# FP4 weight loading shifted by three bytes, and a shorter nibble decode

A Trainium2 kernel in raw Bass, reviewed for correctness before it was run.

## The reference

~~~python
import numpy as np
import jax
import jax.numpy as jnp
def _softmax(x, axis=-1):
    return jax.nn.softmax(x, axis=axis)
def _gelu(x):
    return jax.nn.gelu(x, approximate=True)
def _silu(x):
    return jax.nn.silu(x)
def _sigmoid(x):
    return jax.nn.sigmoid(x)
def _layernorm(x, axis=-1, eps=1e-05):
    m = jnp.mean(x, axis=axis, keepdims=True)
    v = jnp.var(x, axis=axis, keepdims=True)
    return (x - m) / jnp.sqrt(v + eps)
def _scatter_add(tgt, idx, src, axis=0):
    return tgt.at[idx].add(src)
def _segment_sum(src, seg, n):
    return jax.ops.segment_sum(src, seg, n)
kernel_name = 'mk_macaron_d1_jaxref_r8_4b6b0a'
def setup_inputs(seed: int=0):
    np.random.seed(seed)
    _w = jnp.asarray
    def _L0_attn_setup():
        import jax, jax.numpy as jnp
        import numpy as np
        import math
        D_MODEL = 256
        NUM_HEAD = 16
        HEAD_DIM = D_MODEL // NUM_HEAD
        def _trunc_normal(key, shape, std):
            return jax.random.truncated_normal(key, -3.0, 3.0, shape, dtype=jnp.float32) * std
        key = jax.random.key(seed)
        kx, kp, ko = jax.random.split(key, 3)
        b, s = (4, 256)
        x = jax.random.normal(kx, (b, s, D_MODEL), dtype=jnp.float32)
        sigma_p = math.sqrt(2.0 / (D_MODEL + 3 * D_MODEL))
        w_project = _trunc_normal(kp, (3 * D_MODEL, D_MODEL), sigma_p)
        sigma_o = math.sqrt(2.0 / (D_MODEL + D_MODEL))
        w_out = _trunc_normal(ko, (D_MODEL, D_MODEL), sigma_o)
        return {'x': x, 'w_project': w_project, 'w_out': w_out}
    _L0_attn_in = _L0_attn_setup()
    def _L0_ffn_setup():
        import jax, jax.numpy as jnp
        import numpy as np
        BLOCK_SIZE = 32
        HIDDEN_SIZE = 256
        MLP_DIM = 2048
        NVFP4_LUT = jnp.array([0.0, 0.5, 1.0, 1.5, 2.0, 3.0, 4.0, 6.0, 0.0, -0.5, -1.0, -1.5, -2.0, -3.0, -4.0, -6.0], dtype=jnp.float32)
        def dequant_nvfp4(W_packed, scales, block=BLOCK_SIZE):
            N = W_packed.shape[0]
            low = W_packed & 15
            high = W_packed >> 4 & 15
            idx = jnp.stack([low, high], axis=-1).reshape(N, -1)
            vals = NVFP4_LUT[idx]
            K = vals.shape[1]
            vals = vals.reshape(N, K // block, block) * scales[:, :, None]
            return vals.reshape(N, K)
        key = jax.random.key(seed)
        ks = jax.random.split(key, 7)
        x = jax.random.normal(ks[0], (4, 32, HIDDEN_SIZE), dtype=jnp.float32)
        gate_W_packed = jax.random.randint(ks[1], (MLP_DIM, HIDDEN_SIZE // 2), 0, 32, dtype=jnp.int32)
        gate_scales = jax.random.uniform(ks[2], (MLP_DIM, HIDDEN_SIZE // BLOCK_SIZE), dtype=jnp.float32) * 0.1 + 0.001
        up_W_packed = jax.random.randint(ks[3], (MLP_DIM, HIDDEN_SIZE // 2), 0, 32, dtype=jnp.int32)
        up_scales = jax.random.uniform(ks[4], (MLP_DIM, HIDDEN_SIZE // BLOCK_SIZE), dtype=jnp.float32) * 0.1 + 0.001
        down_W_packed = jax.random.randint(ks[5], (HIDDEN_SIZE, MLP_DIM // 2), 0, 32, dtype=jnp.int32)
        down_scales = jax.random.uniform(ks[6], (HIDDEN_SIZE, MLP_DIM // BLOCK_SIZE), dtype=jnp.float32) * 0.1 + 0.001
        return {'x': x, 'gate_W_packed': gate_W_packed, 'gate_scales': gate_scales, 'up_W_packed': up_W_packed, 'up_scales': up_scales, 'down_W_packed': down_W_packed, 'down_scales': down_scales}
    _L0_ffn_in = _L0_ffn_setup()
    _d = {'L0_attn_x': _L0_attn_in['x'], 'L0_attn_w_project': _L0_attn_in['w_project'], 'L0_attn_w_out': _L0_attn_in['w_out'], 'L0_ffn_gate_W_packed': _L0_ffn_in['gate_W_packed'], 'L0_ffn_gate_scales': _L0_ffn_in['gate_scales'], 'L0_ffn_up_W_packed': _L0_ffn_in['up_W_packed'], 'L0_ffn_up_scales': _L0_ffn_in['up_scales'], 'L0_ffn_down_W_packed': _L0_ffn_in['down_W_packed'], 'L0_ffn_down_scales': _L0_ffn_in['down_scales']}
    _x0 = _d['L0_attn_x']
    _d['L0_attn_x'] = jax.random.normal(jax.random.fold_in(jax.random.key(seed), 1), (1, 2048, 256), dtype=_x0.dtype)
    del _x0
    return _d
def reference(L0_attn_x, L0_attn_w_project, L0_attn_w_out, L0_ffn_gate_W_packed, L0_ffn_gate_scales, L0_ffn_up_W_packed, L0_ffn_up_scales, L0_ffn_down_W_packed, L0_ffn_down_scales):
    def _L0_attn_ref(x, w_project, w_out):
        import jax, jax.numpy as jnp
        import numpy as np
        import math
        D_MODEL = 256
        NUM_HEAD = 16
        HEAD_DIM = D_MODEL // NUM_HEAD
        def _trunc_normal(key, shape, std):
            return jax.random.truncated_normal(key, -3.0, 3.0, shape, dtype=jnp.float32) * std
        b, s, d = x.shape
        qkv = jnp.einsum('bsd,od->bso', x, w_project)
        qkv = qkv.reshape(b, s, 3, NUM_HEAD, HEAD_DIM)
        qkv = jnp.transpose(qkv, (2, 0, 3, 1, 4))
        q, k, v = (qkv[0], qkv[1], qkv[2])
        att = jnp.einsum('bhqd,bhkd->bhqk', q, k) / math.sqrt(HEAD_DIM)
        causal = jnp.triu(jnp.ones((s, s), dtype=bool), k=1)
        att = jnp.where(causal[None, None, :, :], jnp.float32(-1000000000.0), att)
        att = jax.nn.softmax(att, axis=-1)
        out = jnp.einsum('bhqk,bhkd->bhqd', att, v)
        out = jnp.transpose(out, (0, 2, 1, 3)).reshape(b, s, d)
        return jnp.einsum('bsd,od->bso', out, w_out)
    def _L0_ffn_ref(x, gate_W_packed, gate_scales, up_W_packed, up_scales, down_W_packed, down_scales):
        import jax, jax.numpy as jnp
        import numpy as np
        BLOCK_SIZE = 32
        HIDDEN_SIZE = 256
        MLP_DIM = 2048
        NVFP4_LUT = jnp.array([0.0, 0.5, 1.0, 1.5, 2.0, 3.0, 4.0, 6.0, 0.0, -0.5, -1.0, -1.5, -2.0, -3.0, -4.0, -6.0], dtype=jnp.float32)
        def dequant_nvfp4(W_packed, scales, block=BLOCK_SIZE):
            N = W_packed.shape[0]
            low = W_packed & 15
            high = W_packed >> 4 & 15
            idx = jnp.stack([low, high], axis=-1).reshape(N, -1)
            vals = NVFP4_LUT[idx]
            K = vals.shape[1]
            vals = vals.reshape(N, K // block, block) * scales[:, :, None]
            return vals.reshape(N, K)
        B, S, H = x.shape
        xt = x.reshape(B * S, H)
        Wg = dequant_nvfp4(gate_W_packed, gate_scales)
        Wu = dequant_nvfp4(up_W_packed, up_scales)
        Wd = dequant_nvfp4(down_W_packed, down_scales)
        gate = jnp.einsum('th,nh->tn', xt, Wg)
        up = jnp.einsum('th,nh->tn', xt, Wu)
        gelu = jnp.tanh(0.7978845608028654 * (gate + 0.044715 * gate ** 3)) * gate * 0.5 + gate * 0.5
        inter = gelu * up
        out = jnp.einsum('tn,hn->th', inter, Wd)
        return out.reshape(B, S, H)
    x = L0_attn_x
    x = x + 0.5 * _L0_ffn_ref(_layernorm(x, axis=-1), L0_ffn_gate_W_packed, L0_ffn_gate_scales, L0_ffn_up_W_packed, L0_ffn_up_scales, L0_ffn_down_W_packed, L0_ffn_down_scales)
    x = x + _L0_attn_ref(_layernorm(x, axis=-1), L0_attn_w_project, L0_attn_w_out)
    x = x + 0.5 * _L0_ffn_ref(_layernorm(x, axis=-1), L0_ffn_gate_W_packed, L0_ffn_gate_scales, L0_ffn_up_W_packed, L0_ffn_up_scales, L0_ffn_down_W_packed, L0_ffn_down_scales)
    return x
_drawn_inputs = setup_inputs
def setup_inputs(seed=0):
    import zlib
    import numpy as np
    out = dict(_drawn_inputs(seed))
    spreads = {}
    factors = {'L0_attn_w_project': 4.753, 'L0_attn_w_out': 4.92}
    for name, (base, spread) in spreads.items():
        noise = np.random.default_rng([zlib.crc32(name.encode()), seed]).standard_normal(out[name].shape)
        drawn = base * np.exp(spread * noise) if base else spread * noise
        out[name] = jnp.asarray(drawn.astype(out[name].dtype))
    for name, factor in factors.items():
        out[name] = (out[name] * factor).astype(out[name].dtype)
    return out
~~~

## The kernel before

This version passed the check below.

Parts that the change does not touch are left out, as marked.

~~~python
import concourse.bass as bass
from concourse import mybir
from contextlib import ExitStack
def macaron_block(nc, x, w_project, w_out, gate_packed, gate_scales, up_packed, up_scales,
                  down_packed, down_scales, out):
    f32, f16, i32 = mybir.dt.float32, mybir.dt.float16, mybir.dt.int32
    ALU, ACT, AX = mybir.AluOpType, mybir.ActivationFunctionType, mybir.AxisListType
    P = 128
    T, D = x.shape[1], x.shape[2]
    F = gate_packed.shape[0]
    BLK = D // gate_scales.shape[1]
    HEADS, HD = 16, D // 16
    TT = T // P
    CT = 512
    NCH = T // CT
    TPC = CT // P
    NT = F // P
    KT = D // P
    NJ = NT // 2
    EPS = 1e-5
    GH = 4
    NG = HEADS // GH
    NPAIR = HEADS // 2
    BIG = 30000.0
    MSCALE = 256.0
    MSCALE_PAIR = 0x5C005C00
    EXP_SCALE = float(HD) ** -0.5
    X_POW, W_POW, P_POW, V_POW = 11, 12, 14, 6
    I_POW = -8
    FP4_POW = 14
    ctx = ExitStack()
    with ctx:
        def sb(name, shape, dt):
            return ctx.enter_context(nc.sbuf_tensor(name, shape, dt))
        def sem(name):
            return ctx.enter_context(nc.semaphore(name))
        xres = sb("xres", [P, TT * D], f32)
        xT = [sb(f"xT{k}", [P, 2, KT, CT], f16) for k in range(2)]
        wg = sb("wg", [P, 2, KT, F], f16)
        wu = sb("wu", [P, 2, KT, F], f16)
        wd = sb("wd", [P, NT, 2 * D], f16)
        wp = sb("wp", [P, 2, KT, 3 * D], f16)
        wo = sb("wo", [P, KT, 2 * D], f16)
        v1 = sb("v1", [P, TT, HEADS, HD + 1], f32)
        ident = sb("ident", [P, P], f32)
        big_id = sb("big_id", [P, P // 2], f16)
        tri_a = sb("tri_a", [P, 2, P], f16)
        tri_b = sb("tri_b", [P, 2, P], f16)
        sg = sb("sg", [P, NT, D // BLK], f32)
        su = sb("su", [P, NT, D // BLK], f32)
        sd = sb("sd", [P, KT, F // BLK], f32)
        amax = sb("amax", [P, 5], f32)
        amax_top = sb("amax_top", [P, 1], f32)
# ... lines 54 to 71 left out
        recip = su[:, 4:8, :].rearrange("p a b -> p (a b)").rearrange("p (r k) -> p r k", r=2)
        m_split = sb("m_split", [P, 2, 2, 2, 8], f16)
        m_rows = sd[0:32, :, :].rearrange("r k b -> r (k b)").bitcast(f16).rearrange("r (g q) -> r g q", g=2)
        ident16 = sb("ident16", [P, P], f16)
        oT = sb("oT", [P, NG, CT], f32)
        qreg = [sb(f"qreg{k}", [P, NPAIR, CT], f16) for k in range(2)]
        kreg = sb("kreg", [P, NPAIR, T], f16)
        inter = sb("inter", [P, 2, NT, CT], f16)
        wreg = sb("wreg", [P, 8, CT], f32)
        p_ring = inter[:, :, :, :].rearrange("p s n t -> p (s n t)").bitcast(f32)\
            .rearrange("p (k a q) -> p k a q", k=8, a=2)
        att = inter[:, 1, 14:16, :].rearrange("p n t -> p (n t)").bitcast(f32).rearrange("p (r d) -> p r d", r=2)
        attT = inter[:, 0, 14:16, :].rearrange("p n t -> p (n t)")\
            .rearrange("p (r s k q) -> p r s k q", r=2, s=2, k=KT)
        kflat = kreg[:, :, :].rearrange("p a t -> p (a t)").bitcast(i32)
        gate_nat, up_nat, down_nat = (kflat[:, k * 2048:(k + 1) * 2048] for k in range(3))
        proj_nat = kflat[:, 6144:6144 + 1536].bitcast(f32)
        out_nat = kflat[:, 7680:8192].bitcast(f32)
        code_pair = [[oT[:, 2 * k + m, :].bitcast(i32) for m in range(2)] for k in range(2)]
        v_flat = v1[:, :, :, :].rearrange("p a h e -> p (a h e)")
        vals = [v_flat[:, 1024 * k:1024 * (k + 1)] for k in range(4)]
        gelu_ring = wreg[:, 0:3, :]
        prod_ring = wreg[:, 3:6, :]
        yn = wreg[:, 6:8, :].rearrange("p a b -> p (a b)").rearrange("p (n d) -> p n d", d=D)
        qk_flat = oT[:, :, :].bitcast(f16).rearrange("p a b -> p (a b)").rearrange("p (s m t) -> p s m t", s=2, m=4)
        qk_dram = nc.dram_tensor("qk_split", [2, 4, P, T], f16, kind="Internal").ap()
        ps = ctx.enter_context(nc.psum_tensor("ps", [P, 8 * 512], f32))
        def bank(b, n=512, at=0):
            return ps[:, 512 * b + at:512 * b + at + n]
        s_scales, s_down_in = sem("scales_in"), sem("down_packed_in")
        s_packed = [[sem(f"{m}_packed_in{q}") for q in range(4)] for m in ("gate", "up")]
        s_proj_in, s_out_in = sem("proj_in"), sem("w_out_in")
        s_x = [sem(f"x_in{k}") for k in range(NCH)]
        s_x_back = sem("x_in0_back")
        s_yn_first, s_xt_first, s_xh_first = sem("first_normalised"), sem("first_half_transposed"), sem("first_half_high")
        s_const = sem("constants")
        s_pool = sem("pool_step")
        s_dve = sem("dve_step")
        s_amax, s_amax_rows = sem("amax"), sem("amax_in_rows")
        s_amax_diag, s_amax_all = sem("amax_on_diagonal"), sem("amax_on_all_partitions")
# ... lines 112 to 132 left out
        NPIECE = 4
# ... lines 134 to 136 left out
        W_BANKS = 3
        GROUP_AT = (0, 0, 1, 1, 3, 4, 6, 6, 11, 12, 13, 13, 16, 18, 18, 21, 22, 24, 26, 26, 28, 29, 29, 31, 31, 31)
        DECODE_AT = (0, 0, 1, 3, 6, 10, 13, 14, 20, 23)
        OTHER_AT = {10: ("statistics", 0), 12: ("statistics", 1), 14: ("statistics", 2), 16: ("statistics", 3),
# ... lines 141 to 156 left out
        NGRP = NG * NCH
        MAIN = [("ffn", 1), ("ffn", 2), ("attention", 0), ("ffn", 3), ("attention", 1), ("ffn", 4), ("attention", 2),
                ("ffn", 5), ("attention", 3), ("ffn", 6), ("ffn", 7)]
        JOBS = [(0, "x"), (1, "x"), (0, "ffn"), (2, "x"), (1, "ffn"), (3, "x"), (2, "ffn"), (0, "attention"),
                (3, "ffn"), (1, "attention"), (2, "attention"), (3, "attention")]
        INPUT_JOB = [0, 1, 3, 5, 7, 9, 10, 11]
        SLOTTED = ("max", "rows", "o", "split", "project", "transpose", "qk", "v")
# ... lines 164 to 166 left out
        def the_order():
# ... lines 168 to 173 left out
            LAG = 0.35
            FFN_UNITS = 36
# ... lines 176 to 180 left out
            COST = {"rows": (0.1, 0.35), "o": (0.25, 1.0), "split": (0.3, 1.15), "project": (0.8, 1.2),
# ... lines 182 to 249 left out
            def ffn(cc):
# ... lines 251 to 256 left out
                if cc <= NCH:
                    project_in[:] = [("v", cc - 1, None), ("qk", cc - 1, 1), ("qk", cc - 1, 0), ("transpose", 2 * cc, None),
                                     ("statistics", 2 * cc, None)]
                for n in range(NT):
                    for kind in ("gate", "up"):
                        b = n % 2 + (0 if kind == "gate" else 2)
                        ready = (gelu_end if kind == "gate" else prod_end).get((cc, n - 2), bank_end[b])
                        run("full", 1.3, max(ready, end["transpose", INPUT_JOB[cc]]))
                        order.append((kind, cc, n, None))
                        if kind == "gate":
                            act = gelu_end[cc, n] = max(act, pe + LAG, inter_end.get((cc, n - 3), 0.0)) + 0.69
# ... lines 268 to 276 left out
                    if not asked and n >= 6 and not chain and len(project_in) < 4:
                        put(("statistics", job, None))
                        asked = True
                while project_in:
                    put(project_in.pop())
                act = max(act, prod_end[cc, NT - 1]) + 0.62
                pool = inter_end[cc, NT - 1] = max(pool, act) + 1.15
                if job is not None:
                    if not asked:
                        put(("statistics", job, None))
                    put(("transpose", job, None))
                for m in range(TPC):
                    for k in range(4):
                        ready = inter_end[cc, 4 * k + 3] if m == 0 else 0.0
                        run("full", 1.3, max(ready, gelu_end[cc, 14 + m] if m < 2 else prod_end[cc, 12 + m]))
                        order.append(("down", cc, (m, k), None))
                        if k == 3:
                            dve = bank_end[m] = max(dve, pe + LAG) + 1.0
                        fill_ffn()
            def pv():
# ... lines 297 to 300 left out
                run("columns", 0.03 + 4 * w / 2400, ready)
                order.append(("pv", pv_next, last, None))
                if last:
                    act = end["copy", n] = pv_in_bank = max(act, pe + LAG) + 0.62
                pv_next += 1
            def pace(now, place_now):
# ... lines 307 to 310 left out
                for n in range(now + 1, NGRP):
# ... lines 312 to 316 left out
                    due = max(due, rest / max(1, pairs + guests))
                return due
            def fill_attention(until, credit):
                while todo:
# ... lines 321 to 326 left out
                    else:
                        break
                return credit
            def attention(c):
                nonlocal pe, act, solo, ring
# ... lines 332 to 334 left out
                for n in range(NG * c, NG * c + NG):
# ... lines 336 to 339 left out
                    for t in range(first_step[n], last_step):
                        j = steps[t][3]
                        w = CT - max(0, P * (j - TPC * c))
                        for hp in range(2):
# ... lines 344 to 346 left out
                            exp_end.append(act)
                            order.append(("scores", t, hp, None))
                            if hp == 1 and pv_next < t:
                                pv()
# ... lines 351 to 353 left out
                for kind, q in (("o", 0), ("o", 1), ("split", 0), ("o", 2), ("split", 1), ("project", 0), ("o", 3),
                                ("split", 2), ("project", 1), ("split", 3), ("project", 2), ("project", 3)):
                    chain.append((kind, TPC * c + q, None))
                chain.reverse()
            for kind, k in MAIN:
                (ffn if kind == "ffn" else attention)(k)
            return order
        order = the_order()
        slots = [(kind, n, u, at) for kind, n, u, at in order if kind in SLOTTED]
        written = {(kind, n): k + 1 for k, (kind, n, _, _) in enumerate(slots) if kind != "max"}
        def in_two(kind, at):
            return kind == "max" and at not in ((4, 5), (6, 7))
        freed_at, place, reads, latest = [], {}, 0, {}
        for kind, n, u, at in slots:
            freed_at.append(max(latest.get(b, 0) for b in at))
            for k, b in enumerate(at):
                latest[b] = reads + (k + 1 if in_two(kind, at) else 1)
            reads += 2 if in_two(kind, at) else 1
            if kind != "max":
                place[kind, n] = reads
        before, seen = [], {"pairs": 0, "groups": 0, "downs": TPC, "slots": 0, "low": 0, "projected": 0}
        for kind, n, u, at in order:
            before.append(dict(seen))
            if kind == "scores":
                seen["pairs"] += 1
            elif kind == "pv" and u:
                seen["groups"] += 1
            elif kind == "down" and u[1] == 3:
                seen["downs"] += 1
            elif kind in SLOTTED:
                seen["slots"] += 1
                if 4 in at:
                    seen["low"] = sum(2 if in_two(x[0], x[3]) else 1 for x in slots[:seen["slots"]])
                if kind == "project":
                    seen["projected"] = seen["slots"]
        def load_packed(queue, m, q):
            dst, src = ((gate_nat, gate_packed), (up_nat, up_packed))[m]
            queue.dma_start(dst[:, 512 * q:512 * q + 512],
                            src.rearrange("(q p r) c -> q p (r c)", p=P, r=TPC)[q]).then_inc(s_packed[m][q], 16)
        def load_scales(queue, dst, src):
            queue.dma_start(dst[:, :, :].rearrange("p (q r) b -> p q (r b)", r=TPC),
                            src.rearrange("(q p r) b -> p q (r b)", p=P, r=TPC)).then_inc(s_scales, 16)
        def load_x(queue, c, tiles, landed):
            queue.dma_start(xres[:, TPC * D * c + D * tiles.start:TPC * D * c + D * tiles.stop]
                            .rearrange("p (n d) -> p n d", d=D),
                            x[0, CT * c + P * tiles.start:CT * c + P * tiles.stop, :]
                            .rearrange("(n p) d -> p n d", p=P)).then_inc(landed, 16)
        ones_row = half_sum[0:3, 0, 0:P]
        @block.sync
        def _(sp):
            load_scales(sp, sg, gate_scales)
            load_packed(sp, 0, 0)
            load_x(sp, 0, slice(2, TPC), s_x_back)
            for q in range(1, NPIECE):
                load_packed(sp, 0, q)
            sp.dma_start(down_nat.rearrange("p (k c) -> p k c", k=KT),
                         down_packed.rearrange("(k p) c -> p k c", p=P)).then_inc(s_down_in, 16)
            sp.dma_start(proj_nat.rearrange("p (m d) -> p m d", d=D),
                         w_project.rearrange("(m p) d -> p m d", p=P)).then_inc(s_proj_in, 16)
            sp.dma_start(out_nat.rearrange("p (m d) -> p m d", d=D),
                         w_out.rearrange("(m p) d -> p m d", p=P)).then_inc(s_out_in, 16)
            for k in range(1, NCH):
                load_x(sp, k, slice(0, TPC), s_x[k])
            def stack_source(c, m0, half, part):
                return qk_dram[part, m0:m0 + 2, :, CT * c:CT * (c + 1)]\
                    .rearrange("m (p a d) t -> a d (m p) t", a=2, d=HD)[half]
            def spread(c):
                cols = slice(CT * c, CT * (c + 1))
                sp.wait_ge(s_slot_read, place["qk", c])
                sp.dma_start(qk_dram[:, :, :, cols].rearrange("s m p t -> p s m t"), qk_flat).then_inc(s_qk_out, 16)
                if c == 0:
                    sp.wait_ge(s_ones, 6)
                sp.wait_ge(s_qk_out, 16 * (c + 1))
                for half in range(2):
                    for row in range(3):
                        r = 64 * half + HD * row
                        sp.dma_start(kreg[r:r + HD, :, cols],
                                     stack_source(c, 2, half, (0, 0, 1)[row])).then_inc(s_kstack[c], 16)
                if c >= 2:
                    sp.wait_ge(s_score, 2 * first_step[NG * (c - 1)])
                for half in range(2):
                    for row in range(3):
                        r = 64 * half + HD * row
                        sp.dma_start(qreg[c % 2][r:r + HD, :, :],
                                     stack_source(c, 0, half, (0, 1, 0)[row])).then_inc(s_qstack[c], 16)
            def load_maxima(n):
                c, g = n // NG, n % NG
                sp.wait_ge(s_slot_read, place["rows", n])
                for a in range(2):
                    r = 64 * a + 3 * HD
                    dst = qreg[c % 2][r:r + 2, 2 * g:2 * g + 2, :].rearrange("r a t -> r (a t)")
                    sp.dma_start(dst.rearrange("r (k q) -> r k q", q=P),
                                 m_rows[16 * a:16 * a + 16, n % 2, :]).then_inc(s_mdma[n % 2], 16)
            def store(c):
                sp.wait_ge(s_resid, 1 + TPC * (NCH + c + 1))
                sp.dma_start(out[0, CT * c:CT * (c + 1), :].rearrange("(n p) d -> p n d", p=P),
                             xres[:, TPC * D * c:TPC * D * (c + 1)].rearrange("p (n d) -> p n d", d=D))\
                  .then_inc(s_store, 16)
            for kind, n, u, at in order:
                if kind == "v":
                    spread(n)
                elif kind == "rows":
                    load_maxima(n)
                elif kind == "down" and n >= NCH and u == (TPC - 1, 3):
                    store(n - NCH)
            sp.wait_ge(s_store, 16 * NCH)
        def normalise(pool, own, job, chunk):
            pool.wait_ge(s_stats, job + 1)
            own(pool.tensor_scalar(neg_mean[:, :], mv[:, :, 0], -1.0, None, ALU.mult))
            own(pool.tensor_scalar(rstd[:, :], mv[:, :, 1], EPS, 2.0 ** (-2 * X_POW), ALU.add, ALU.mult))
            own(pool.tensor_tensor(rstd[:, :], rstd[:, :], minus_half[:, :], ALU.pow))
            if not job:
                pool.sem_inc(s_rstd, 1)
                return
            if job < 3:
                pool.wait_ge(s_xt, job)
            else:
                pool.wait_ge(s_slot, written["transpose", job - 1])
            for n in range(TPC):
                last = pool.tensor_scalar(yn[:, n, :], xres[:, D * (TPC * chunk + n):D * (TPC * chunk + n + 1)],
                                          neg_mean[:, n:n + 1], rstd[:, n:n + 1], ALU.add, ALU.mult)
            last.then_inc(s_yn, 1)
        @block.gpsimd
        def _(pool):
            step = [0]
            def own(ins):
                ins.then_inc(s_pool, 1)
                step[0] += 1
                pool.wait_ge(s_pool, step[0])
            own(pool.memset(ones_row, 1.0))
            own(pool.memset(ident[:, :], 0.0))
            pool.affine_select(out=ident[:, :], in_=ident[:, :], compare_op=ALU.not_equal, fill=1.0,
                               base=0, pattern=[[-1, P]], channel_multiplier=1).then_inc(s_const, 1)
            own(pool.memset(minus_half[:, :], -0.5))
            own(pool.memset(ident16[:, :], 0.0))
            own(pool.affine_select(out=ident16[:, :], in_=ident16[:, :], compare_op=ALU.not_equal, fill=1.0,
                                   base=0, pattern=[[-1, P]], channel_multiplier=1))
            pool.wait_ge(s_scales, 48)
            def decoded(n):
                m, q = pieces[n]
                pool.wait_ge(s_code, n + 1)
                if n >= 4:
                    pool.wait_ge(s_wt, 2 * (n - 4) + 2)
                rows = 4 if m < 2 else KT
                codes = [c.bitcast(f16).rearrange("p (r j two) -> p r j two", r=rows, two=2)[:, :, :, 1]
                         for c in code_pair[n % 2]]
                scales = (sg[:, 4 * q:4 * q + 4, :], su[:, 4 * q:4 * q + 4, :], sd[:, :, 16 * q:16 * q + 16])[m]
                for k in range(2):
                    dst = vals[n % 4].rearrange("p (r k j) -> p r k j", r=rows, k=2)[:, :, k, :]\
                        .rearrange("p r (b e) -> p r b e", e=BLK // 2)
                    last = pool.tensor_tensor(
                        dst, codes[k].rearrange("p r (b e) -> p r b e", e=BLK // 2),
                        scales.unsqueeze(3).to_broadcast(list(dst.shape)), ALU.mult)
                last.then_inc(s_vals, 1)
            decoded(0)
            normalise(pool, own, 0, 0)
            decoded(1)
            for kind, n in first:
                if kind == "decode":
                    decoded(n)
                elif kind == "up":
                    pool.wait_ge(s_ihigh, n + 1)
                    pool.tensor_tensor(inter[:, 1, n, :], prod_ring[:, n % 3, :], inter[:, 0, n, :],
                                       ALU.subtract).then_inc(s_inter, 1)
                elif kind == "normalise":
                    normalise(pool, own, n, JOBS[n][0])
            pool.wait_ge(s_wt, len(groups))
            H = P // 2
            v_half, k_quarter = TT * HEADS * (HD + 1) // 2, NPAIR * T // 2 // 4
            def constants(k):
                if k < 2:
                    pool.memset(v_flat[:, v_half * k:v_half * k + v_half], 1.0).then_inc(s_ones, 1)
                elif k < 6:
                    pool.memset(kflat[:, k_quarter * (k - 2):k_quarter * (k - 1)], MSCALE_PAIR).then_inc(s_ones, 1)
                    if k == 5:
                        pool.memset(tri_a[:, :, :], -BIG)
                        pool.memset(tri_b[:, :, :], -BIG)
                        own(pool.memset(big_id[:, :], 0.0))
                elif k < 8:
                    a = k - 6
# ... lines 534 to 544 left out
            for (kind, n, u, at), had in zip(order, before):
                if kind == "statistics":
                    normalise(pool, own, n, JOBS[n][0])
                elif kind == "up":
                    k = n * NT + u
# ... lines 550 to 556 left out
        def w_bank(k):
            return bank(4 + k % W_BANKS)
        def group_banks(k):
            kind, j = groups[k]
            src = w_bank(k).rearrange("p (k n) -> p k n", k=KT)
            if kind in ("gate", "up", "proj"):
                w = {"gate": wg, "up": wu, "proj": wp}[kind]
                return src, [w[:, s, :, 256 * j:256 * j + 256] for s in range(2)]
            w, a = (wd, 2 * j) if kind == "down" else (wo, 0)
            return src, [w[:, a:a + 2, D * s:D * s + D] for s in range(2)]
        MATRIX = ("gate", "up", "down", "proj", "out")
        def factor(k):
            m = MATRIX.index(groups[k][0])
            return mul_w[:, m:m + 1]
        def down_bank(n):
            return bank(n)
        HALF = CT // 2
        XT_BANKS = [bank(6 + h).rearrange("p (k t) -> p k t", k=KT) for h in range(2)]
# ... lines 575 to 583 left out
        def _(act):
# ... lines 585 to 592 left out
            def weights_high(k):
                src, (high, _) = group_banks(k)
                act.wait_ge(s_wt, k + 1)
                act.wait_ge(s_scaled, 1 if groups[k][0] in MATRIX[:3] else 2)
                act.activation(high, src, ACT.Copy, scale=factor(k)).then_inc(s_wh, 1)
            def x_high_half(half):
                act.activation(xT[0][:, 0, :, HALF * half:HALF * half + HALF], XT_BANKS[half], ACT.Copy)\
                   .then_inc(s_xh if half else s_xh_first, 1)
            def first_chunk():
                for kind, n in first:
                    if kind == "gate":
# ... lines 604 to 607 left out
                        if n >= 2:
                            high(0, n - 2)
                    elif kind == "weights":
                        weights_high(n)
                high(0, NT - 2)
                high(0, NT - 1)
                act.wait_ge(s_xt, 2)
                x_high_half(0)
                x_high_half(1)
            def high(cc, n, projected=0):
                k = cc * NT + n
                act.wait_ge(s_prod, k + 2)
# ... lines 620 to 632 left out
            for (kind, n, u, at), had in zip(order, before):
# ... lines 634 to 647 left out
                elif kind == "gate":
# ... lines 649 to 653 left out
                    if u:
                        high(n, u - 1, had["projected"])
                elif kind == "up" and u == NT - 1:
                    high(n, u, had["projected"])
                elif kind == "transpose":
                    act.wait_ge(s_slot, slot + 1)
                    act.activation(xT[JOBS[n][1] == "ffn"][:, 0, :, :],
                                   ps[:, 512 * at[0]:512 * at[0] + 1024].rearrange("p (k t) -> p k t", k=KT),
                                   ACT.Copy).then_inc(s_xh, 1)
                elif kind == "qk":
                    if n and u == 0:
                        act.wait_ge(s_qk_out, 16 * n)
                        if n >= 2:
                            act.wait_ge(s_slot, written["o", TPC * (n - 2) + TPC - 1])
                    act.wait_ge(s_slot, slot + 1)
                    act.activation(qk_flat[:, 0, 2 * u:2 * u + 2, :],
                                   ps[:, 512 * at[0]:512 * at[0] + 1024].rearrange("p (m t) -> p m t", m=2),
                                   ACT.Copy, scale=s_qk[:, 0:1]).then_inc(s_qkh, 1)
                slot += kind in SLOTTED
        @block.vector
        def _(dve):
            step = [0]
            def own(ins):
                ins.then_inc(s_dve, 1)
                step[0] += 1
                dve.wait_ge(s_dve, step[0])
            dve.sem_inc(s_prod, 1)
            dve.sem_inc(s_resid, 1)
            dve.wait_ge(s_scales, 48)
            for k, s in enumerate((sg, su, sd)):
                last = dve.tensor_reduce(amax[:, k:k + 1], s[:, :, :].rearrange("p a b -> p (a b)"), AX.X,
                                         ALU.max, apply_absolute_value=True)
            last.then_inc(s_amax, 1)
            def statistics(chunk, n):
                dve.bn_stats(stats[:, n, :], xres[:, bass.ds(chunk * (TPC * D) + n * D, D)]).then_inc(s_dve, 1)
            def aggregate():
                for n in range(TPC):
                    last = dve.bn_aggr(mv[:, n, :], stats[:, n, :])
                last.then_inc(s_stats, 1)
            def weights_low(k):
                src, (high, low) = group_banks(k)
                dve.wait_ge(s_wh, k + 1)
                dve.scalar_tensor_tensor(out=low, in0=src, scalar=factor(k), in1=high, op0=ALU.mult,
                                         op1=ALU.subtract).then_inc(s_wl, 1)
            def decode(n):
                m, q = pieces[n]
                if m < 2:
                    dve.wait_ge(s_packed[m][q], 16)
                elif q == 0:
                    dve.wait_ge(s_down_in, 16)
                nat = (gate_nat, up_nat, down_nat)[m]
                if m < 2:
                    w = nat[:, 512 * q:512 * q + 512]
                else:
                    w = nat.rearrange("p (k c) -> p k c", k=KT)[:, :, 256 * q:256 * q + 256]
                def like(t):
                    return t if m < 2 else t.rearrange("p (k c) -> p k c", k=KT)
                if n >= 2:
                    dve.wait_ge(s_vals, n - 1)
                for k in range(2):
                    dve.tensor_scalar(like(code_pair[n % 2][k]), w, 28 - 4 * k, 3, ALU.logical_shift_left,
                                      ALU.arith_shift_right).then_inc(s_dve, 1)
                for k in range(2):
                    step[0] += 1
                    dve.wait_ge(s_dve, step[0])
                    c = code_pair[n % 2][k]
                    last = dve.tensor_scalar(c, c, -0x72000000, None, ALU.bitwise_and)
                last.then_inc(s_code, 1)
            def amax_on_diagonal(turn, count):
                dve.wait_ge(s_amax_rows, turn)
                own(dve.tensor_reduce(amax_top[0:count, :], bank(7, P)[0:count, :], AX.X, ALU.max))
                dve.tensor_tensor(amax_diag[0:count, 0:count], ident[0:count, 0:count],
                                  amax_top[0:count, 0:1].to_broadcast([count, count]), ALU.mult)\
                   .then_inc(s_amax_diag, 1)
            def powers(turn, cols, power):
                dve.wait_ge(s_amax_all, turn)
                r, i = pow_r[:, cols], pow_i[:, cols]
                own(dve.tensor_scalar(r, bank(7, cols.stop - cols.start, P), 2.0 ** -60, None, ALU.max))
                own(dve.tensor_scalar(r.bitcast(i32), r.bitcast(i32), 0x7F800000, None, ALU.bitwise_and))
                own(dve.tensor_scalar(i.bitcast(i32), r.bitcast(i32), -1.0, float(254 << 23), ALU.mult, ALU.add))
                own(dve.tensor_scalar(mul_w[:, cols], i, 2.0 ** power, None, ALU.mult))
            decode(0)
            dve.wait_ge(s_const, 1)
            amax_on_diagonal(1, 3)
            dve.wait_ge(s_x[0], 16)
            for n in range(TPC):
                if n == 2:
                    dve.wait_ge(s_x_back, 16)
                statistics(0, n)
            step[0] += TPC
            dve.wait_ge(s_dve, step[0])
            aggregate()
            powers(1, slice(0, 3), W_POW + FP4_POW)
            dve.sem_inc(s_scaled, 1)
            dve.wait_ge(s_rstd, 1)
            for n in range(TPC):
                dve.tensor_scalar(yn[:, n, :], xres[:, D * n:D * n + D], neg_mean[:, n:n + 1],
                                  rstd[:, n:n + 1], ALU.add, ALU.mult).then_inc(s_yn_first if n < TPC - 1 else s_yn, 1)
            dve.tensor_scalar(kappa[:, :], pow_i[:, 0:1], 2.0 ** (I_POW - X_POW - W_POW), None, ALU.mult)
            dve.tensor_scalar(gelu_in[:, :], pow_r[:, 0:1], 2.0 ** (-X_POW - W_POW), None, ALU.mult)
            def x_low_half(half):
                t = slice(HALF * half, HALF * half + HALF)
                last = dve.tensor_tensor(xT[0][:, 1, :, t], XT_BANKS[half], xT[0][:, 0, :, t], ALU.subtract)
# ... lines 757 to 764 left out
            weights_low(1)
            own(dve.tensor_scalar(tmp1[:, :], pow_r[:, 0:1], pow_r[:, 1:2], 0.5 * 2.0 ** (-I_POW - W_POW),
                                  ALU.mult, ALU.mult))
            own(dve.tensor_scalar(s_down[:, :], tmp1[:, :], pow_r[:, 2:3], None, ALU.mult))
            def projections_amax():
                dve.wait_ge(s_proj_in, 16)
# ... lines 771 to 774 left out
            def projections_powers():
                powers(2, slice(3, 5), P_POW)
                dve.tensor_scalar(s_qk[:, :], pow_r[:, 3:4], 2.0 ** (-X_POW - P_POW), None, ALU.mult)
                dve.tensor_scalar(s_out[:, :], pow_r[:, 3:4], pow_r[:, 4:5], 2.0 ** (-V_POW - P_POW),
                                  ALU.mult, ALU.mult).then_inc(s_scaled, 1)
# ... lines 780 to 787 left out
            def residual(cc, n):
                k, row = cc * TPC + n, D * (TPC * (cc % NCH) + n)
                dve.wait_ge(s_down_done, k + 2)
                dst = xres[:, row:row + D]
                dve.scalar_tensor_tensor(out=half_sum[:, n % 2, :], in0=down_bank(n)[:, D:2 * D],
                                         scalar=s_down[:, 0:1], in1=dst, op0=ALU.mult, op1=ALU.add).then_inc(s_half, 1)
                dve.wait_ge(s_half, k + 1)
                dve.scalar_tensor_tensor(out=dst, in0=down_bank(n)[:, 0:D], scalar=s_down[:, 0:1],
                                         in1=half_sum[:, n % 2, :], op0=ALU.mult, op1=ALU.add).then_inc(s_resid, 1)
            def first_chunk():
                for kind, n in first:
# ... lines 799 to 804 left out
                    elif kind == "statistics":
# ... lines 806 to 808 left out
                        statistics(1, n)
                        step[0] += 1
                        if n == TPC - 1:
                            dve.wait_ge(s_dve, step[0])
                            aggregate()
                    elif kind == "widest":
# ... lines 815 to 830 left out
            def maxima(kind, n, unit, at, had):
                c, r = n // NG, n % 2
                if kind == "statistics":
# ... lines 834 to 839 left out
                    for k in range(TPC):
                        statistics(chunk, k)
                    step[0] += TPC
                    dve.wait_ge(s_dve, step[0])
                    aggregate()
                    return
                if kind == "negate":
                    dve.wait_ge(s_slot_read, read[0])
                    m = m_part[:, r, 0, :]
                    if c:
                        m = m_all[:, r, :]
                        own(dve.tensor_reduce(m, m_part[:, r, 0:c + 1, :].rearrange("p j k -> p k j"), AX.X, ALU.max))
                    m = m.rearrange("p (a k) -> p a k", a=2)
                    own(dve.tensor_scalar(m_split[:, r, :, 0, :], m, -1.0 / MSCALE, None, ALU.mult))
                    dve.scalar_tensor_tensor(out=m_split[:, r, :, 1, :], in0=m, scalar=-1.0 / MSCALE,
                                             in1=m_split[:, r, :, 0, :], op0=ALU.mult,
# ... lines 856 to 890 left out
                elif kind == "v":
# ... lines 892 to 894 left out
                    dve.tensor_scalar(heads, ps[:, 512 * at[0]:512 * at[0] + 1024].rearrange("p (k e) -> p k e", e=HD),
                                      2.0 ** (V_POW - X_POW - P_POW), None, ALU.mult).then_inc(s_slot_read, 1)
                elif kind == "rows":
                    if n >= 2:
# ... lines 899 to 921 left out
        def _(pe):
# ... lines 923 to 953 left out
            def transpose_x(n):
# ... lines 955 to 957 left out
                return last
            def three_passes(dst, w, cols, buf=0):
                for kt in range(KT):
                    pe.matmul(dst, w[:, 0, kt, cols], xT[buf][:, 0, kt, :], start=(kt == 0), stop=False)
# ... lines 962 to 1040 left out
            def planned(kind, n, unit, at, had):
# ... lines 1042 to 1100 left out
                slot[0] += 1
            def masked(dst, tri):
                for u in range(2):
                    for a in range(2):
# ... lines 1105 to 1125 left out
            def weighted_values(t, had):
                n, c, g, j = steps[t]
                q0 = max(0, P * (j - TPC * c))
                if j == 0:
                    if n:
                        pe.wait_ge(s_o, n)
                    pe.wait_ge(s_slot_read, had["low"])
                    pe.wait_ge(s_slot_read, place["v", c])
                for h in range(GH):
# ... lines 1135 to 1157 left out
_INS = ["L0_attn_x", "L0_attn_w_project", "L0_attn_w_out", "L0_ffn_gate_W_packed", "L0_ffn_gate_scales",
        "L0_ffn_up_W_packed", "L0_ffn_up_scales", "L0_ffn_down_W_packed", "L0_ffn_down_scales"]
def kernel(**inputs):
# ... lines 1161 to 1166 left out
    for name in _INS:
        a = _np.ascontiguousarray(inputs[name])
        arrays[f"in_{name}"] = a
        args.append(nc.dram_tensor(f"in_{name}", a.shape, _mybir.dt.from_np(a.dtype), kind="ExternalInput").ap())
    shape = inputs["L0_attn_x"].shape
    args.append(nc.dram_tensor("out_x", shape, _mybir.dt.float32, kind="ExternalOutput").ap())
# ... lines 1173 to 1176 left out
~~~

## The change

Each packed FP4 code is an int32 whose useful byte is the lowest one, and the decode wants its nibbles at the top of the word. The load now views DRAM and SBUF as bytes and starts three bytes early, so every SBUF word arrives as the code shifted left by 24. The high nibble then needs one two-operation VectorE instruction and the low nibble two, so a piece takes three instructions instead of four. The first word of each matrix has no preceding bytes, so GpSimd zeroes it and a short separate DMA fills partition 0.

~~~diff
--- before.py
+++ after.py
@@ -2,9 +2,9 @@
 from concourse import mybir
 from contextlib import ExitStack
 def macaron_block(nc, x, w_project, w_out, gate_packed, gate_scales, up_packed, up_scales,
                   down_packed, down_scales, out):
-    f32, f16, i32 = mybir.dt.float32, mybir.dt.float16, mybir.dt.int32
+    f32, f16, i32, u8 = mybir.dt.float32, mybir.dt.float16, mybir.dt.int32, mybir.dt.uint8
     ALU, ACT, AX = mybir.AluOpType, mybir.ActivationFunctionType, mybir.AxisListType
     P = 128
     T, D = x.shape[1], x.shape[2]
     F = gate_packed.shape[0]
@@ -387,10 +387,18 @@
                 if kind == "project":
                     seen["projected"] = seen["slots"]
         def load_packed(queue, m, q):
             dst, src = ((gate_nat, gate_packed), (up_nat, up_packed))[m]
-            queue.dma_start(dst[:, 512 * q:512 * q + 512],
-                            src.rearrange("(q p r) c -> q p (r c)", p=P, r=TPC)[q]).then_inc(s_packed[m][q], 16)
+            load_low_bytes_on_top(queue, dst[:, 512 * q:512 * q + 512], src, q, s_packed[m][q])
+        def load_low_bytes_on_top(queue, dst, src, q, landed):
+            row = 4 * dst.shape[1]
+            to, flat = dst.bitcast(u8), src.rearrange("n c -> (n c)").bitcast(u8)
+            if q:
+                queue.dma_start(to, flat[P * row * q - 3:P * row * (q + 1) - 3].rearrange("(p b) -> p b", b=row))                     .then_inc(landed, 16)
+                return
+            queue.dma_start(to[1:P, :], flat[row - 3:P * row - 3].rearrange("(p b) -> p b", b=row))                 .then_inc(landed, 16)
+            queue.wait_ge(s_pool, 1)
+            queue.dma_start(to[0:1, 3:row], flat[0:row - 3].rearrange("(p b) -> p b", p=1)).then_inc(landed, 16)
         def load_scales(queue, dst, src):
             queue.dma_start(dst[:, :, :].rearrange("p (q r) b -> p q (r b)", r=TPC),
                             src.rearrange("(q p r) b -> p q (r b)", p=P, r=TPC)).then_inc(s_scales, 16)
         def load_x(queue, c, tiles, landed):
@@ -405,10 +413,10 @@
             load_packed(sp, 0, 0)
             load_x(sp, 0, slice(2, TPC), s_x_back)
             for q in range(1, NPIECE):
                 load_packed(sp, 0, q)
-            sp.dma_start(down_nat.rearrange("p (k c) -> p k c", k=KT),
-                         down_packed.rearrange("(k p) c -> p k c", p=P)).then_inc(s_down_in, 16)
+            for k in range(KT):
+                load_low_bytes_on_top(sp, down_nat[:, 1024 * k:1024 * k + 1024], down_packed, k, s_down_in)
             sp.dma_start(proj_nat.rearrange("p (m d) -> p m d", d=D),
                          w_project.rearrange("(m p) d -> p m d", p=P)).then_inc(s_proj_in, 16)
             sp.dma_start(out_nat.rearrange("p (m d) -> p m d", d=D),
                          w_out.rearrange("(m p) d -> p m d", p=P)).then_inc(s_out_in, 16)
@@ -479,8 +487,9 @@
             def own(ins):
                 ins.then_inc(s_pool, 1)
                 step[0] += 1
                 pool.wait_ge(s_pool, step[0])
+            own(pool.memset(kflat[0:1, 0:6144].rearrange("p (m c) -> p m c", m=3)[:, :, 0:1], 0))
             own(pool.memset(ones_row, 1.0))
             own(pool.memset(ident[:, :], 0.0))
             pool.affine_select(out=ident[:, :], in_=ident[:, :], compare_op=ALU.not_equal, fill=1.0,
                                base=0, pattern=[[-1, P]], channel_multiplier=1).then_inc(s_const, 1)
@@ -697,11 +706,11 @@
                                          op1=ALU.subtract).then_inc(s_wl, 1)
             def decode(n):
                 m, q = pieces[n]
                 if m < 2:
-                    dve.wait_ge(s_packed[m][q], 16)
+                    dve.wait_ge(s_packed[m][q], 16 if q else 32)
                 elif q == 0:
-                    dve.wait_ge(s_down_in, 16)
+                    dve.wait_ge(s_down_in, 48)
                 nat = (gate_nat, up_nat, down_nat)[m]
                 if m < 2:
                     w = nat[:, 512 * q:512 * q + 512]
                 else:
@@ -709,16 +718,14 @@
                 def like(t):
                     return t if m < 2 else t.rearrange("p (k c) -> p k c", k=KT)
                 if n >= 2:
                     dve.wait_ge(s_vals, n - 1)
-                for k in range(2):
-                    dve.tensor_scalar(like(code_pair[n % 2][k]), w, 28 - 4 * k, 3, ALU.logical_shift_left,
-                                      ALU.arith_shift_right).then_inc(s_dve, 1)
-                for k in range(2):
-                    step[0] += 1
-                    dve.wait_ge(s_dve, step[0])
-                    c = code_pair[n % 2][k]
-                    last = dve.tensor_scalar(c, c, -0x72000000, None, ALU.bitwise_and)
+                low, high = code_pair[n % 2]
+                own(dve.tensor_scalar(like(low), w, 4, 3, ALU.logical_shift_left, ALU.arith_shift_right))
+                dve.tensor_scalar(low, low, -0x72000000, None, ALU.bitwise_and).then_inc(s_dve, 1)
+                last = dve.tensor_scalar(like(high), w, 3, -0x72000000, ALU.arith_shift_right, ALU.bitwise_and)
+                step[0] += 1
+                dve.wait_ge(s_dve, step[0])
                 last.then_inc(s_code, 1)
             def amax_on_diagonal(turn, count):
                 dve.wait_ge(s_amax_rows, turn)
                 own(dve.tensor_reduce(amax_top[0:count, :], bank(7, P)[0:count, :], AX.X, ALU.max))
~~~

## The check

The check is the build for the chip, then a run in the instruction-level simulator with its race detector on. The run must end, and the outputs must be finite and agree with the reference within bounds. The ways it can end:

A. it passes
B. a data race: two accesses to the same memory (SBUF, PSUM or DRAM) that nothing orders, a PSUM bank conflict among them
C. a semaphore race: a wait that different increments can meet, or an increment or clear that is not ordered with a wait and can change what the wait sees
D. deadlock or hang: instructions wait on each other for ever, whether the build finds the cycle, the simulator stops, or the run times out
E. NaN or inf turns up in an output or on the way
F. wrong values: finite, but they differ from the reference by more than the check allows
G. a read of memory that was never written or still holds another tile's data, or an access out of bounds
H. the build refuses the kernel: no space, an operand or instruction that the hardware rules do not allow, or a check of the builder such as low-precision accumulation
I. the chip stops the program with an error

## The review, before the run

**Byte layout.** Destination byte j of a partition receives flat byte `j - 3` of that partition's range. Word w therefore holds bytes 1–3 of the previous code, with byte 0 of its own code on top.
- Gate and up: `row = 4 * 512 = 2048` bytes. The old `(q p r) c` layout put partition p of piece q at flat byte (128q + p)·2048, which is the same place.
- Down: `row = 4096`, and the old `(k p) c` layout put it at (128k + p)·4096, also the same.
- For q = 0, partitions 1..127 take `flat[row - 3:P * row - 3]`, exactly 127 rows. Partition 0 takes `flat[0:row - 3]` into `to[0:1, 3:row]`, with `row - 3` bytes on each side.
- For q ≥ 1, the slice starts at `P * row * q - 3` and ends three bytes short of the next piece. Nothing runs out of bounds.

**Uninitialised bytes.** Only bytes 0–2 of word 0 on partition 0 have no source. The memset view over `kflat[0:1, 0:6144]` with `m=3` hits words 0, 2048 and 4096. Those are the first words of `gate_nat`, `up_nat` and `down_nat`, so the three gaps are covered.

**Memset against DMA.** The memset writes four bytes, and the partition-0 DMA rewrites the fourth. `queue.wait_ge(s_pool, 1)` stands between them, and the memset is GpSimd's first `own`, so it makes the first increment of `s_pool`. The DMA issued before that wait touches partitions 1..127 only. VectorE is ordered after the memset through the DMA's semaphore. Pieces after q = 0 on the same queue also follow the wait.

**Counts.** `s_packed[m][0]` gets 16 + 16 and is awaited at 32; the others get 16 and are awaited at 16. `s_down_in` gets 32 for k = 0 and 16 for k = 1, and is awaited at 48. Every wait asks for the full total, so it does not matter which DMA lands first. The DMA engines page of the Trainium skill says only the full count means all data has landed.

**`s_pool`.** GpSimd's private step count moves with the extra `own`, and only GpSimd increments it in the code shown. Hidden code with an absolute wait on it would be one step early. None appears: `ones_row` and `ident` are published through `s_const`.

**Deadlock.** GpSimd's memset waits for nothing. SP and the other loading queue wait only for it, so there is no cycle.

**Decode arithmetic.** With w' = code·2^24, the low path `(w' << 4) >> 3` equals the old `(w << 28) >> 3`. The high path `w' >> 3` equals the old `(w << 24) >> 3`. The mask 0x8E000000 keeps bits 31 and 27–25 in both, so stray lower bytes cannot matter. Shifts and AND both work on raw bits, as the scalar-operand page of the skill describes. The old code already used this negative mask and `arith_shift_right` as a second operation.

**VectorE ordering.** `own` separates the low shift from its in-place AND. The high path reads `w` and writes the other buffer. There are two `s_dve` increments and two steps, as before. `s_code` rides on the high instruction; relying on in-order completion for the low AND is what the old code did. Reuse of `code_pair` is still guarded by `dve.wait_ge(s_vals, n - 1)`. The later GpSimd overwrite of `kflat` still follows `s_wt`.

**Legality.** Byte operands may start anywhere by the SBUF page of the skill, and source and destination are both u8, so no cast is asked of the SP queue. A 127-partition transfer uses one DMA engine, which costs speed only. The memset has a static step of 2048 words.

**Least trust.** The builder's handling of `src.rearrange("n c -> (n c)").bitcast(u8)` on a one-dimensional DRAM view deserves the least. Next is `last.then_inc(s_code, 1)` attached after a later wait has been emitted. Both look like ordinary uses of views and instruction handles.

Chances: A 0.85, B 0.03, C 0.02, D 0.01, E 0.005, F 0.025, G 0.015, H 0.04, I 0.005.

Forecast: A.

## The result

The version passed the check.

## An earlier try

An earlier version of this change read memory that it had not written, or went out of bounds:

~~~text
RuntimeError: Attempt to read data for sbuf tensor kreg (id: 45) accessed memory that's partially uninitialized
~~~

From that version to this one:

~~~diff
--- before.py
+++ after.py
@@ -382,40 +382,46 @@
                 seen["downs"] += 1
             elif kind in SLOTTED:
                 seen["slots"] += 1
                 if 4 in at:
                     seen["low"] = sum(2 if in_two(x[0], x[3]) else 1 for x in slots[:seen["slots"]])
                 if kind == "project":
                     seen["projected"] = seen["slots"]
         def load_packed(queue, m, q):
             dst, src = ((gate_nat, gate_packed), (up_nat, up_packed))[m]
-            queue.dma_start(dst[:, 512 * q:512 * q + 512].bitcast(u8)[:, 3:2048],
-                            src.rearrange("(q p r) c -> q p (r c)", p=P, r=TPC)[q].bitcast(u8)[:, 0:2045])\
-                 .then_inc(s_packed[m][q], 16)
+            load_low_bytes_on_top(queue, dst[:, 512 * q:512 * q + 512], src, q, s_packed[m][q])
+        def load_low_bytes_on_top(queue, dst, src, q, landed):
+            row = 4 * dst.shape[1]
+            to, flat = dst.bitcast(u8), src.rearrange("n c -> (n c)").bitcast(u8)
+            if q:
+                queue.dma_start(to, flat[P * row * q - 3:P * row * (q + 1) - 3].rearrange("(p b) -> p b", b=row))                     .then_inc(landed, 16)
+                return
+            queue.dma_start(to[1:P, :], flat[row - 3:P * row - 3].rearrange("(p b) -> p b", b=row))                 .then_inc(landed, 16)
+            queue.wait_ge(s_pool, 1)
+            queue.dma_start(to[0:1, 3:row], flat[0:row - 3].rearrange("(p b) -> p b", p=1)).then_inc(landed, 16)
         def load_scales(queue, dst, src):
             queue.dma_start(dst[:, :, :].rearrange("p (q r) b -> p q (r b)", r=TPC),
                             src.rearrange("(q p r) b -> p q (r b)", p=P, r=TPC)).then_inc(s_scales, 16)
         def load_x(queue, c, tiles, landed):
             queue.dma_start(xres[:, TPC * D * c + D * tiles.start:TPC * D * c + D * tiles.stop]
                             .rearrange("p (n d) -> p n d", d=D),
                             x[0, CT * c + P * tiles.start:CT * c + P * tiles.stop, :]
                             .rearrange("(n p) d -> p n d", p=P)).then_inc(landed, 16)
         ones_row = half_sum[0:3, 0, 0:P]
         @block.sync
         def _(sp):
             load_scales(sp, sg, gate_scales)
             load_packed(sp, 0, 0)
             load_x(sp, 0, slice(2, TPC), s_x_back)
             for q in range(1, NPIECE):
                 load_packed(sp, 0, q)
-            sp.dma_start(down_nat.rearrange("p (k c) -> p k c", k=KT).bitcast(u8)[:, :, 3:4096],
-                         down_packed.rearrange("(k p) c -> p k c", p=P).bitcast(u8)[:, :, 0:4093])\
-              .then_inc(s_down_in, 16)
+            for k in range(KT):
+                load_low_bytes_on_top(sp, down_nat[:, 1024 * k:1024 * k + 1024], down_packed, k, s_down_in)
             sp.dma_start(proj_nat.rearrange("p (m d) -> p m d", d=D),
                          w_project.rearrange("(m p) d -> p m d", p=P)).then_inc(s_proj_in, 16)
             sp.dma_start(out_nat.rearrange("p (m d) -> p m d", d=D),
                          w_out.rearrange("(m p) d -> p m d", p=P)).then_inc(s_out_in, 16)
             for k in range(1, NCH):
                 load_x(sp, k, slice(0, TPC), s_x[k])
             def stack_source(c, m0, half, part):
                 return qk_dram[part, m0:m0 + 2, :, CT * c:CT * (c + 1)]\
                     .rearrange("m (p a d) t -> a d (m p) t", a=2, d=HD)[half]
@@ -476,18 +482,19 @@
                                           neg_mean[:, n:n + 1], rstd[:, n:n + 1], ALU.add, ALU.mult)
             last.then_inc(s_yn, 1)
         @block.gpsimd
         def _(pool):
             step = [0]
             def own(ins):
                 ins.then_inc(s_pool, 1)
                 step[0] += 1
                 pool.wait_ge(s_pool, step[0])
+            own(pool.memset(kflat[0:1, 0:6144].rearrange("p (m c) -> p m c", m=3)[:, :, 0:1], 0))
             own(pool.memset(ones_row, 1.0))
             own(pool.memset(ident[:, :], 0.0))
             pool.affine_select(out=ident[:, :], in_=ident[:, :], compare_op=ALU.not_equal, fill=1.0,
                                base=0, pattern=[[-1, P]], channel_multiplier=1).then_inc(s_const, 1)
             own(pool.memset(minus_half[:, :], -0.5))
             own(pool.memset(ident16[:, :], 0.0))
             own(pool.affine_select(out=ident16[:, :], in_=ident16[:, :], compare_op=ALU.not_equal, fill=1.0,
                                    base=0, pattern=[[-1, P]], channel_multiplier=1))
             pool.wait_ge(s_scales, 48)
@@ -694,21 +701,21 @@
                 last.then_inc(s_stats, 1)
             def weights_low(k):
                 src, (high, low) = group_banks(k)
                 dve.wait_ge(s_wh, k + 1)
                 dve.scalar_tensor_tensor(out=low, in0=src, scalar=factor(k), in1=high, op0=ALU.mult,
                                          op1=ALU.subtract).then_inc(s_wl, 1)
             def decode(n):
                 m, q = pieces[n]
                 if m < 2:
-                    dve.wait_ge(s_packed[m][q], 16)
+                    dve.wait_ge(s_packed[m][q], 16 if q else 32)
                 elif q == 0:
-                    dve.wait_ge(s_down_in, 16)
+                    dve.wait_ge(s_down_in, 48)
                 nat = (gate_nat, up_nat, down_nat)[m]
                 if m < 2:
                     w = nat[:, 512 * q:512 * q + 512]
                 else:
                     w = nat.rearrange("p (k c) -> p k c", k=KT)[:, :, 256 * q:256 * q + 256]
                 def like(t):
                     return t if m < 2 else t.rearrange("p (k c) -> p k c", k=KT)
                 if n >= 2:
                     dve.wait_ge(s_vals, n - 1)
~~~

## Which parts matter

Each of these was run through the same check:

- the change without its part at lines 701 to 703 (from `dve.wait_ge(s_packed[m][q], 16)`) of the kernel before: failed with a semaphore race ("SemaphoreRace: DVE (I-2802) waits for semaphore $102 gate_packed_in0 >= 16, which can be met by SP (I-53) (incremented it to 16) and also by SP (I-55) (incremented it to 32): on hardware the wait may pass after either.")
- the change without its part at lines 713 to 720 (from `for k in range(2):`) of the kernel before: gave wrong values ("output 0 (1, 2048, 256): relative error 1.340e+00 (under 2e-2 is asked for); farthest at (0, 1738, 56): 74.39761352539062 for -35.808624267578125")

## Why

**The uninitialised bytes decided the earlier try.** That version copied `[:, 0:2045]` into `[:, 3:2048]` for each gate and up piece, and 4093 bytes into `3:4096` for each half of the down matrix. Bytes 0 to 2 of the first word of every gate and up piece and of each half of the down matrix, on all 128 partitions, had no writer.

The decode reads whole int32 words, and the run stopped with "Attempt to read data for sbuf tensor kreg (id: 45) accessed memory that's partially uninitialized". By arithmetic those bytes cannot reach the result, since the mask keeps only bits that come from the top byte. The simulator objects to the read all the same.

**How this version fills them.** It shifts one flat byte stream, so the first three bytes of each partition come from the end of the one before.
- For gate and up, `flat[row - 3:P * row - 3]` with row 2048 is bytes 2045 to 262141, which is 260096 = 127 · 2048 and lands on partitions 1 to 127.
- `flat[0:row - 3]` puts 2045 bytes into `to[0:1, 3:row]`.
- Only three bytes per matrix are left, on partition 0. The memset over `kflat[0:1, 0:6144]` with `m=3` writes words 0, 2048 and 4096, the first words of the three matrices.

A memset of one matrix only, or at the wrong stride, would leave the same kind of gap (not run).

**Memset before DMA.** The memset writes four bytes, and the partition-0 DMA writes the fourth again. `queue.wait_ge(s_pool, 1)` orders them, because the memset is the first `own` on GpSimd and each `own` waits before the next. Placed after `own(pool.memset(ones_row, 1.0))`, it would no longer be what the wait at 1 stands for (not run). The DMA ahead of that wait writes partitions 1 to 127 only, so it needs no order with the memset. GpSimd waits on nothing before the memset, so the wait on it closes no cycle.

**Counts.** The first piece is now two DMAs of 16 on one semaphore, so the wait became `16 if q else 32`. Without that part the run failed: `gate_packed_in0 >= 16` could be met by SP I-53 or SP I-55. `s_down_in` receives 16 + 16 for k = 0 and 16 for k = 1, and is awaited at 48. The run without the part stopped at the gate semaphore, so the need for 48 by itself rests on the count.

**Decode must match the layout.** Each word now holds its code shifted left by 24.
- Low nibble: `<< 4` then arithmetic `>> 3` equals the old `<< 28`, `>> 3`.
- High nibble: `>> 3` alone equals the old `<< 24`, `>> 3`.
- The mask `-0x72000000` is 0x8E000000, so it keeps the sign at bit 31 and the magnitude at bits 25 to 27.

With the old decode on the new layout the relative error was 1.340e+00. Left shifts of 28 and 24 push the useful byte out of the word. What remains is byte 1 of the previous code, which is zero because codes are below 32, so every FP4 weight should decode to zero. The run shows wrong values but does not show that they were zeros.

**VectorE order.** `own` stands between the low shift and the in-place AND on `low`. The step count still advances by two per decode. `s_code` rides on the high instruction, which comes after the low AND in program order. The old code left its first AND without its own increment before `s_code`. Dropping `own` there was not run.

**Not settled.** No run isolates the memset, the wait on `s_pool` or the 48. No timing is shown, so whether three decode instructions beat four after the extra DMAs is open.

## On a chip

The pass leaves open whether GpSimd always sees the low AND's output on a chip, since `s_code` is attached only to the later high instruction; the PSUM page of the Trainium skill says an engine-attached update fires on that instruction's completion, and nothing shown speaks of an earlier one's write as another engine sees it. The code before the change relied on the same thing. The cost of the DMA over 127 partitions, which the DMA engines page puts on a single engine when it is issued from SP, was not measured either.

## The review in hindsight

The review forecast a pass and was right. The deciding step was following every unwritten byte: "Only bytes 0–2 of word 0 on partition 0 have no source", followed by matching the memset view to words 0, 2048 and 4096. That is the place where the earlier try failed, where the gap stood on all 128 partitions of every gate and up piece and of each half of the down matrix.

Its count for the first gate piece was also confirmed: the 16 + 16 awaited at 32 is what the semaphore-race run turns on. Its claim that the new shifts fit the new layout agrees with the run in which the old decode gave wrong values.

The review says "stray lower bytes cannot matter", which is true of the values; the earlier try shows that such bytes must still be written, because the simulator checks the read and not the use. The review covered that separately, so its conclusion stands. The place it trusted least, the one-dimensional byte view of DRAM, gave no trouble in the build.

## What to carry to other kernels

When a load is shifted by some bytes, list the bytes of each destination word that no transfer writes, on every partition and in every piece; unless something else, such as a memset, has written them, a whole-word read like the decode's fails in the simulator even if a later mask throws them away. When one transfer is split in two on the same semaphore, raise the wait to the full new total, because a wait at the old value can be met by either transfer. Change the load layout and the decode together, and work the shifts out bit by bit, since the new layout with the old decode gave finite but wrong values here.
